# Compressed interaction network over embedding gathers, with top MLP

A Trainium2 kernel in raw Bass, and a series of changes to it. Each change is traced through the code, then its result is given.

The kernel processes 1024 rows in eight tiles of 128: the pool queue gathers 32 embedding rows per example into `emb`, TensorE transposes them into `stage`, and a DRAM scratch copy supplies the `rolled` field chunks. Each tile runs six phases, three interaction layers for two halves of the 16 embedding columns; VectorE and the pool multiply `rolled` by the previous layer into `zd` and `zg`, and TensorE contracts those products into `acc`. ScalarE applies ReLU, VectorE and then `zsum` on TensorE sum over the embedding columns, and the top MLP of tile t - 1 runs between the phases of tile t. A head section builds the first four chunks of tile 0's half 0 by one-hot matmuls, with operands that sit in slots of `zg`. All order across engines comes from counted semaphores, with the thresholds on the products computed from the plans `FIRST` and `STEADY`.

## The inputs

The reference program's inputs, by name, type and shape:

~~~text
dense_ctx: float32 [1024, 16]
ids: int32 [1024, 32]
tbl_0: float32 [1250, 16]
tbl_1: float32 [1000, 16]
tbl_2: float32 [1000, 16]
tbl_3: float32 [1000, 16]
tbl_4: float32 [125000, 16]
tbl_5: float32 [1250, 16]
tbl_6: float32 [12500, 16]
tbl_7: float32 [1000, 16]
tbl_8: float32 [1000, 16]
tbl_9: float32 [12500, 16]
tbl_10: float32 [1000, 16]
tbl_11: float32 [12500, 16]
tbl_12: float32 [12500, 16]
tbl_13: float32 [12500, 16]
tbl_14: float32 [1000, 16]
tbl_15: float32 [1250, 16]
tbl_16: float32 [1000, 16]
tbl_17: float32 [125000, 16]
tbl_18: float32 [1250, 16]
tbl_19: float32 [1000, 16]
tbl_20: float32 [12500, 16]
tbl_21: float32 [12500, 16]
tbl_22: float32 [12500, 16]
tbl_23: float32 [1250, 16]
tbl_24: float32 [125000, 16]
tbl_25: float32 [1000, 16]
tbl_26: float32 [125000, 16]
tbl_27: float32 [1000, 16]
tbl_28: float32 [12500, 16]
tbl_29: float32 [125000, 16]
tbl_30: float32 [1250, 16]
tbl_31: float32 [1000, 16]
W_top1: float32 [208, 512]
b_top1: float32 [512]
W_top2: float32 [512, 256]
b_top2: float32 [256]
W_top3: float32 [256, 1]
L0_rec_W0: float32 [32, 32, 64]
L0_rec_W1: float32 [32, 64, 64]
L0_rec_W2: float32 [32, 64, 64]
~~~

## The kernel

This version passes the check below.

~~~python
from contextlib import ExitStack
import numpy as np
import concourse.bass as bass
from concourse import mybir
F32 = mybir.dt.float32
I32 = mybir.dt.int32
U32 = mybir.dt.uint32
ALU = mybir.AluOpType
ACT = mybir.ActivationFunctionType
AX_X = mybir.AxisListType.X
P = 128
FIELDS = 32
DIM = 16
BATCH = 1024
MAPS = 64
TB = 128
TILES = BATCH // TB
HALF = 512
STREAM = 2 * HALF
COLS = TB * DIM
NCH = FIELDS * MAPS // P
BASES = [1, 5, 9, 13, 0, 2, 3, 4, 6, 7, 8, 10, 11, 12, 14, 15]
L0CH = 4
H1, H2 = 512, 256
DENSE = 16
ZD_ROWS = MAPS + DENSE
PHASES = [(0, 0), (1, 0), (0, 1), (1, 1), (0, 2), (1, 2)]
POOL_CHUNKS = [0, 0, 4, 2, 4, 2]
POOL_CHUNKS_FIRST = [0, 0, 0, 0, 4, 2]
WARM_PRODUCTS = 4
ZD_BUFS = 3
ZG_BUFS = 4
GATHERS_NEXT = {3: 7, 5: 5}
GATHERS_LATER = {9: 2, 11: 18}
DMA_RING = 8192
class Plan:
    def __init__(self, pool_chunks, like=None):
        self.phases = []
        nd = ng = 0
        for p, (_, layer) in enumerate(PHASES):
            n = L0CH if layer == 0 else NCH
            first_pool = n - pool_chunks[p]
            dve = [("dve", nd + i, j, min(2, first_pool - j)) for i, j in enumerate(range(0, first_pool, 2))]
            pool = [("pool", ng + i, j, 1) for i, j in enumerate(range(first_pool, n))]
            order, taken = [], 0
            for i, item in enumerate(dve):
                order.append(item)
                while taken < len(pool) and (taken + 1) * len(dve) <= (i + 1) * (len(pool) + 1):
                    order.append(pool[taken])
                    taken += 1
            self.phases.append((dve, pool, order + pool[taken:]))
            nd += len(dve)
            ng += len(pool)
        self.total = {"dve": nd, "pool": ng}
        self.steady = self.total if like is None else like.total
        self.end = {who: [sum(len(x[k]) for x in self.phases[:p + 1]) for p in range(6)]
                    for k, who in enumerate(("dve", "pool"))}
    def slot(self, who, n):
        bufs = ZD_BUFS if who == "dve" else ZG_BUFS
        return (n + self.steady[who] - self.total[who]) % bufs
STEADY = Plan(POOL_CHUNKS)
FIRST = Plan(POOL_CHUNKS_FIRST, like=STEADY)
def is_first(t):
    return isinstance(t, int) and t == 0
def plan_of(t):
    return FIRST if is_first(t) else STEADY
def count(who, t, n):
    if is_first(t):
        return n
    return STEADY.total[who] * t + (FIRST.total[who] - STEADY.total[who] + n)
def freed_at(who, t, n):
    plan = plan_of(t)
    slot = plan.slot(who, n)
    before = [x for x in range(n) if plan.slot(who, x) == slot]
    if before:
        return count(who, t, before[-1] + 1)
    if is_first(t):
        return None
    last = max(x for x in range(STEADY.total[who]) if STEADY.slot(who, x) == slot)
    return count(who, t, last + 1 - STEADY.total[who])
def build_cin_tower(nc, ids, dense_t, tables, w0a, w0b, w0c, w12, wtop1, btop1, wtop2, btop2, wtop3,
                    eye, eye2, select, out):
    with ExitStack() as ctx:
        def sb(name, shape, dt=F32):
            return ctx.enter_context(nc.sbuf_tensor(name, shape, dt))
        def psum(name, shape):
            return ctx.enter_context(nc.psum_tensor(name, shape, F32))
        def sem(name):
            return ctx.enter_context(nc.semaphore(name))
        rolled = sb("rolled", [P, NCH, COLS])
        zd = sb("zd", [P, ZD_BUFS, 2, STREAM])
        zg = sb("zg", [P, ZG_BUFS, STREAM])
        xk_sb = sb("xk_sb", [P, 2, STREAM])
        relu_ab = sb("relu_ab", [P, 2, HALF])
        x0t = sb("x0t", [P, FIELDS * DIM // P, TB])
        emb = sb("emb", [P, FIELDS * DIM])
        ids_sb = sb("ids_sb", [P, TILES, FIELDS], I32)
        ids_tile = sb("ids_tile", [P, FIELDS], I32)
        w0 = sb("w0", [P, L0CH + 1, MAPS])
        w0rev = sb("w0rev", [P, L0CH, MAPS])
        w12_sb = sb("w12_sb", [P, 2, NCH, MAPS])
        wt1a = sb("wt1a", [P, H1])
        wt1b = sb("wt1b", [ZD_ROWS, H1])
        wt2 = sb("wt2", [P, H1 // P, H2])
        wt3 = sb("wt3", [P, H2 // P])
        bt1 = sb("bt1", [P, H1 // P])
        bt2 = sb("bt2", [P, H2 // P])
        eye_sb = sb("eye_sb", [P, P])
        eye2_sb = sb("eye2_sb", [P, MAPS])
        zpart = sb("zpart", [P, 3, 2, TB])
        z01 = sb("z01", [P, TB])
        z2d = sb("z2d", [ZD_ROWS, TB])
        h1 = sb("h1", [P, H1 // P, TB])
        h2 = sb("h2", [P, H2 // P, TB])
        y_sb = sb("y_sb", [1, TB])
        head_x0 = zg[:, 3, 0:HALF]
        head_select = zg[:, 1:3, :].rearrange("r a c -> r (a c)")[:, 0:(L0CH + 1) * 2 * P].rearrange(
            "r (j h p) -> r j h p", h=2, p=P)
        acc = psum("acc", [P, 2, HALF])
        xk_ps = psum("xk_ps", [P, 2, STREAM])
        stage = psum("stage", [P, FIELDS * DIM // P, TB])
        mlp = psum("mlp", [P, HALF])
        scratch = nc.dram_tensor("x0_scratch", [2, FIELDS, DIM, TB], F32, kind="Internal").ap()
        out_row = out.rearrange("b o -> o b")
        const_in = sem("const_in")
        const_count = 16 * 18
        head_transposed = sem("head_transposed")
        head_x0_ready = sem("head_x0_ready")
        head_picked = sem("head_picked")
        head_rolled = sem("head_rolled")
        w0_zeroed = sem("w0_zeroed")
        w0_ready = sem("w0_ready")
        act_warm = sem("act_warm")
        ids_in = sem("ids_in")
        ids_copied = sem("ids_copied")
        gathered = sem("gathered")
        first_gathered = [sem(f"first_gathered{g}") for g in range(FIELDS * DIM // P)]
        transposed = sem("transposed")
        x0t_ready = sem("x0t_ready")
        base_in = [sem("base_x_in"), sem("base_y_in")]
        base_ps = sem("base_ps")
        squares_ready = sem("squares_ready")
        scratch_in = sem("scratch_in")
        rolled_in = [[sem(f"rolled_{'xy'[s]}{j}_in") for j in range(NCH)] for s in range(2)]
        zd_ready = sem("zd_ready")
        zd_used = sem("zd_used")
        zg_ready = sem("zg_ready")
        zg_used = sem("zg_used")
        xk_ps_ready = sem("xk_ps_ready")
        xk_sb_ready = sem("xk_sb_ready")
        relu_ready = sem("relu_ready")
        reduced = sem("reduced")
        dense_in = sem("dense_in")
        zsum_done = sem("zsum_done")
        zsum_sb = sem("zsum_sb")
        h1_done = sem("h1_done")
        h1_sb = sem("h1_sb")
        h2_done = sem("h2_done")
        h2_sb = sem("h2_sb")
        y_done = sem("y_done")
        y_ready = sem("y_ready")
        out_done = sem("out_done")
        block = ctx.enter_context(nc.Block())
        def twice(x, w):
            return bass.AP(x.tensor, x.offset, [x.ap[0], [0, w], x.ap[-1]])
        def head_bank(j, h):
            if j % 2 == 0:
                return xk_ps[:, 1, h * HALF:(h + 1) * HALF]
            if j == 1:
                return acc[:, h, :]
            return (stage[:, :, :].rearrange("p g b -> p (g b)"), mlp[:, :])[h]
        def wait_rolled(eng, t, s, j):
            if s == 0 and j < L0CH:
                if is_first(t):
                    eng.wait_ge(head_rolled, 2 * (j + 1))
                else:
                    eng.wait_ge(rolled_in[s][j], 16 * t)
            else:
                eng.wait_ge(rolled_in[s][j], 16 * (t + 1))
        @block.sync
        def _(sp):
            def known(value):
                return value if isinstance(value, int) else sp.snap(sp.to_reg(value))
            def at(t):
                return t * TB if isinstance(t, int) else sp.snap(t * TB)
            def load_dense(first):
                sp.dma_start(z2d[MAPS:ZD_ROWS, :], dense_t[:, bass.ds(first, TB)]).then_inc(dense_in, 16)
            def store_y(m):
                first = at(m)
                sp.wait_ge(y_ready, m + 1)
                sp.dma_start(out_row[:, bass.ds(first, TB)], y_sb[:, :]).then_inc(out_done, 16)
            def store_scratch(tiles):
                sp.wait_ge(x0t_ready, tiles)
                for copy in range(2):
                    sp.dma_start(scratch[copy].rearrange("(g f) d b -> (f d) g b", g=x0t.shape[1]),
                                 x0t[:, :, :]).then_inc(scratch_in, 16)
            def rows_from(first, s, step):
                return bass.AP(scratch.tensor, scratch.offset + first * COLS + s * STREAM,
                               [[COLS, FIELDS], [step * COLS, 4], [1, STREAM]])
            def load_base(s):
                sp.dma_start(xk_sb[:, s, :], rows_from(0, s, 0)).then_inc(base_in[s], 16)
            def load_rolled(s, j):
                sp.dma_start(rolled[:, j, s * STREAM:(s + 1) * STREAM],
                             rows_from(BASES[j], s, 1)).then_inc(rolled_in[s][j], 16)
            first = L0CH
            load_order = ([(0, j) for j in range(-1, first)] + [(1, j) for j in range(-1, first)]
                          + [(0, j) for j in range(first, NCH)] + [(1, j) for j in range(first, NCH)])
            sp.dma_start(ids_sb[:, 0, :], ids[0:TB, :]).then_inc(ids_in, 16)
            sp.dma_start(ids_sb[:, 1:, :], ids[TB:, :].rearrange("(t b) f -> b t f", b=TB)).then_inc(ids_in, 16)
            sp.dma_start(eye_sb[:, :], eye).then_inc(const_in, 16)
            sp.dma_start(head_select, select).then_inc(const_in, 16)
            sp.wait_ge(w0_zeroed, 2)
            sp.dma_start(w0[:, 0:L0CH, :], w0a).then_inc(const_in, 16)
            sp.dma_start(w0rev[:, 0:L0CH - 1, :], w0b[:, 0:L0CH - 1, :]).then_inc(const_in, 16)
            for q in range(3):
                sp.dma_start(w0rev[q:P:4, L0CH - 1, :], w0b[q:P:4, L0CH - 1, :]).then_inc(const_in, 16)
            sp.dma_start(w0[0:P:4, L0CH, :], w0c).then_inc(const_in, 16)
            sp.dma_start(w12_sb[:, 0, :, :], w12[0]).then_inc(const_in, 16)
            sp.dma_start(w12_sb[:, 1, :, :], w12[1]).then_inc(const_in, 16)
            sp.dma_start(wt1a[:, :], wtop1[0:P, :]).then_inc(const_in, 16)
            sp.dma_start(wt1b[:, :], wtop1[P:P + ZD_ROWS, :]).then_inc(const_in, 16)
            sp.dma_start(wt2[:, :, :], wtop2.rearrange("(c p) n -> p c n", p=P)).then_inc(const_in, 16)
            sp.dma_start(wt3[:, :], wtop3).then_inc(const_in, 16)
            sp.dma_start(bt1[:, :], btop1).then_inc(const_in, 16)
            sp.dma_start(bt2[:, :], btop2).then_inc(const_in, 16)
            sp.dma_start(eye2_sb[:, :], eye2).then_inc(const_in, 16)
            sp.dma_start(z2d[MAPS:ZD_ROWS, :], dense_t[:, 0:TB]).then_inc(const_in, 16)
            store_scratch(1)
            sp.wait_ge(scratch_in, 32)
            for s, j in load_order:
                if s == 0 and j < L0CH:
                    continue
                if j < 0:
                    load_base(s)
                else:
                    load_rolled(s, j)
            def tile(t, ahead=True):
                if ahead:
                    dve_count, pool_count, x0t_count = (
                        known(count("dve", t, plan_of(t).end["dve"][3])),
                        known(count("pool", t, plan_of(t).end["pool"][3])), known(t + 2))
                    sp.wait_ge(zd_ready, dve_count)
                    sp.wait_ge(zg_ready, pool_count)
                    store_scratch(x0t_count)
                if not is_first(t):
                    first = at(t)
                    sp.wait_ge(h1_done, t)
                    load_dense(first)
                if ahead:
                    freed = {}
                    for s in range(2):
                        dve_items, pool_items, _ = plan_of(t).phases[4 + s]
                        for _, n, j, w in dve_items:
                            for c in range(w):
                                freed[(s, j + c)] = (zd_ready, count("dve", t, n + 1))
                        for _, n, j, _ in pool_items:
                            freed[(s, j)] = (zg_ready, count("pool", t, n + 1))
                    base_free = [known(count("pool", t, plan_of(t).end["pool"][4 + s])) for s in range(2)]
                    sp.wait_ge(scratch_in, 32 * (t + 2))
                    for s, j in load_order:
                        if j < 0:
                            sp.wait_ge(zg_ready, base_free[s])
                            load_base(s)
                        else:
                            sp.wait_ge(*freed[(s, j)])
                            load_rolled(s, j)
                if not is_first(t):
                    store_y(t - 1)
            tile(0)
            with sp.Fori(1, TILES - 2) as t:
                tile(t)
            tile(TILES - 2)
            tile(TILES - 1, ahead=False)
            store_y(TILES - 1)
            sp.wait_ge(out_done, 16 * TILES)
        @block.gpsimd
        def _(pool):
            def gather(index, f, landed=gathered):
                pool.indirect_dma_start(emb[:, f * DIM:(f + 1) * DIM], None, tables[f],
                                        bass.IndirectOffsetOnAxis(index[:, f:f + 1].bitcast(U32), 0)
                                        ).then_inc(landed, 16)
            def product(t, p, n, j):
                s, layer = PHASES[p]
                free = freed_at("pool", t, n)
                if free is not None:
                    pool.wait_ge(zg_used, free)
                if layer == 1 or is_first(t):
                    wait_rolled(pool, t, s, j)
                nc.gpsimd.tensor_tensor(zg[:, plan_of(t).slot("pool", n), :],
                                        rolled[:, j, s * STREAM:(s + 1) * STREAM],
                                        xk_sb[:, s, :], ALU.mult).then_inc(zg_ready, 1)
            pool.wait_ge(ids_in, 32)
            for f in range(FIELDS):
                gather(ids_sb[:, 0, :], f, landed=first_gathered[f * DIM // P])
            pool.wait_ge(transposed, 1)
            pool.wait_ge(head_transposed, 1)
            for f in range(FIELDS):
                gather(ids_sb[:, 1, :], f)
            def tile(t, later=True, following=True):
                plan = plan_of(t)
                start = min(GATHERS_LATER)
                for p in range(2, 6):
                    if plan.phases[p][1]:
                        pool.wait_ge(xk_sb_ready, 16 * t + 4 * (p - 1))
                    for _, n, j, _ in plan.phases[p][1]:
                        place = n + STEADY.total["pool"] - plan.total["pool"]
                        if later and place == start - 1:
                            pool.wait_ge(gathered, 16 * FIELDS * (t + 1))
                        if later and place == start:
                            pool.wait_ge(ids_copied, t + 1)
                            pool.wait_ge(transposed, t + 2)
                        product(t, p, n, j)
                        if later and place == start - 1:
                            nc.gpsimd.tensor_copy(ids_tile[:, :], ids_sb[:, t + 2, :]).then_inc(ids_copied, 1)
                        if following and place in GATHERS_NEXT:
                            done = sum(GATHERS_LATER.values()) + sum(
                                k for x, k in GATHERS_NEXT.items() if x < place)
                            for f in range(done, done + GATHERS_NEXT[place]):
                                gather(ids_tile, f)
                        if later and place in GATHERS_LATER:
                            done = sum(k for x, k in GATHERS_LATER.items() if x < place)
                            for f in range(done, done + GATHERS_LATER[place]):
                                gather(ids_tile, f)
            tile(0, following=False)
            with pool.Fori(1, TILES - 2) as t:
                tile(t)
            tile(TILES - 2, later=False)
            tile(TILES - 1, later=False, following=False)
        @block.vector
        def _(dve):
            nc.vector.memset(w0[:, L0CH, :], 0.0).then_inc(w0_zeroed, 1)
            nc.vector.memset(w0rev[:, L0CH - 1, :], 0.0).then_inc(w0_zeroed, 1)
            dve.wait_ge(const_in, const_count)
            nc.vector.tensor_tensor(w0[:, 0:L0CH, :], w0[:, 0:L0CH, :], w0rev[:, :, :],
                                    ALU.add).then_inc(w0_ready, 1)
            dve.wait_ge(head_transposed, 1)
            nc.vector.tensor_copy(head_x0[:, :], acc[:, 0, :]).then_inc(head_x0_ready, 1)
            def reduce_d(t, p):
                s, layer = PHASES[p]
                dve.wait_ge(relu_ready, 6 * t + (p + 1))
                nc.vector.tensor_reduce(zpart[:, layer, s, :],
                                        relu_ab[:, s, :].rearrange("p (d b) -> p b d", b=TB),
                                        AX_X, ALU.add).then_inc(reduced, 1)
            def tile(t):
                y0, x1, y1, x2, y2 = plan_of(t).end["dve"][0:5]
                reduces = {y0 + 1: (t - 1, 5), x1 + 4: (t, 0), y1: (t, 1), y1 + 3: (t, 2), x2 + 3: (t, 3),
                           y2 + 3: (t, 4)}
                for p, (s, layer) in enumerate(PHASES):
                    if layer == 0:
                        dve.wait_ge(base_ps, 4 * t + 2 * (s + 1))
                        if is_first(t) and s == 0:
                            dve.wait_ge(squares_ready, 1)
                    else:
                        dve.wait_ge(xk_ps_ready, 16 * t + 4 * (p - 1))
                    for _, n, j, w in plan_of(t).phases[p][0]:
                        free = freed_at("dve", t, n)
                        if free is not None:
                            dve.wait_ge(zd_used, free)
                        for c in range(j, j + w):
                            if layer == 0 or (layer == 1 and c >= L0CH):
                                wait_rolled(dve, t, s, c)
                        nc.vector.tensor_tensor(zd[:, plan_of(t).slot("dve", n), 0:w, :],
                                                rolled[:, j:j + w, s * STREAM:(s + 1) * STREAM],
                                                twice(xk_ps[:, s, :], w), ALU.mult).then_inc(zd_ready, 1)
                        if n in reduces and not (is_first(t) and reduces[n][1] == 5):
                            if reduces[n][1] == 0 and not is_first(t):
                                dve.wait_ge(zsum_done, t)
                            reduce_d(*reduces[n])
            tile(0)
            with dve.Fori(1, TILES - 2) as t:
                tile(t)
            tile(TILES - 2)
            tile(TILES - 1)
            reduce_d(TILES - 1, 5)
        @block.scalar
        def _(act):
            def transposes_to_sb(t):
                act.wait_ge(transposed, t + 1)
                if not is_first(t):
                    act.wait_ge(scratch_in, 32 * t)
                nc.scalar.copy(x0t[:, :, :], stage[:, :, :]).then_inc(x0t_ready, 1)
            def base_to_ps(t, s):
                if not is_first(t):
                    act.wait_ge(zd_ready, count("dve", t, STEADY.end["dve"][4 + s] - STEADY.end["dve"][5]))
                act.wait_ge(base_in[s], 16 * (t + s))
                for h in range(2):
                    nc.scalar.copy(xk_ps[:, s, h * HALF:(h + 1) * HALF],
                                   xk_sb[:, s, h * HALF:(h + 1) * HALF]).then_inc(base_ps, 1)
                act.wait_ge(base_ps, 4 * t + 2 * (s + 1))
                nc.scalar.activation(xk_sb[:, s, :], xk_sb[:, s, :], ACT.Square).then_inc(squares_ready, 1)
            def evacuate(t, p):
                s, layer = PHASES[p]
                who, n, _, _ = plan_of(t).phases[p][2][-1]
                act.wait_ge(zd_used if who == "dve" else zg_used, count(who, t, n + 1))
                if layer < 2:
                    for dst, ready in ((xk_ps, xk_ps_ready), (xk_sb, xk_sb_ready)):
                        for h in range(2):
                            for copy in range(2):
                                nc.scalar.activation(
                                    dst[copy * MAPS:(copy + 1) * MAPS, s, h * HALF:(h + 1) * HALF],
                                    acc[h * MAPS:(h + 1) * MAPS, s, :], ACT.Relu).then_inc(ready, 1)
                if not (is_first(t) and p < 2):
                    act.wait_ge(reduced, 6 * t + (p - 1))
                nc.scalar.activation(relu_ab[:, s, :], acc[:, s, :], ACT.Relu).then_inc(relu_ready, 1)
            def zsum_to_sb(m):
                act.wait_ge(zsum_done, m + 1)
                nc.scalar.copy(z01[:, :], mlp[:, 0:TB]).then_inc(zsum_sb, 1)
                nc.scalar.copy(z2d[0:MAPS, :], mlp[0:MAPS, TB:2 * TB]).then_inc(zsum_sb, 1)
            def h1_to_sb(m):
                act.wait_ge(h1_done, m + 1)
                for c in range(H1 // P):
                    nc.scalar.activation(h1[:, c, :], mlp[:, c * TB:(c + 1) * TB], ACT.Relu,
                                         bias=bt1[:, c:c + 1]).then_inc(h1_sb, 1)
            def h2_to_sb(m):
                act.wait_ge(h2_done, m + 1)
                for c in range(H2 // P):
                    nc.scalar.activation(h2[:, c, :], mlp[:, c * TB:(c + 1) * TB], ACT.Relu,
                                         bias=bt2[:, c:c + 1]).then_inc(h2_sb, 1)
            def y_to_sb(m):
                act.wait_ge(y_done, m + 1)
                if not is_first(m):
                    act.wait_ge(out_done, 16 * m)
                nc.scalar.copy(y_sb[:, :], mlp[0:1, 0:TB]).then_inc(y_ready, 1)
            act.wait_ge(const_in, const_count)
            nc.scalar.activation(y_sb[0:1, 0:1], bt1[0:1, 0:1], ACT.Relu).then_inc(act_warm, 1)
            transposes_to_sb(0)
            def head_chunk(j):
                for h in range(2):
                    act.wait_ge(head_picked, 2 * j + h + 1)
                    nc.scalar.copy(rolled[:, j, h * HALF:(h + 1) * HALF], head_bank(j, h)
                                   ).then_inc(head_rolled, 1)
            act.wait_ge(base_ps, 2)
            nc.scalar.activation(xk_sb[:, 0, :], xk_ps[:, 0, :], ACT.Square).then_inc(squares_ready, 1)
            head_chunk(0)
            head_chunk(1)
            head_chunk(2)
            head_chunk(3)
            act.wait_ge(head_rolled, 2 * L0CH)
            act.wait_ge(act_warm, 1)
            def tile(t, ahead=True):
                zero = is_first(t)
                base_to_ps(t, 1)
                evacuate(t, 0)
                evacuate(t, 1)
                if not zero:
                    zsum_to_sb(t - 1)
                evacuate(t, 2)
                if not zero:
                    h1_to_sb(t - 1)
                evacuate(t, 3)
                if ahead:
                    transposes_to_sb(t + 1)
                if not zero:
                    h2_to_sb(t - 1)
                evacuate(t, 4)
                if not zero:
                    y_to_sb(t - 1)
                if ahead:
                    base_to_ps(t + 1, 0)
                evacuate(t, 5)
            tile(0)
            with act.Fori(1, TILES - 2) as t:
                tile(t)
            tile(TILES - 2)
            tile(TILES - 1, ahead=False)
            zsum_to_sb(TILES - 1)
            h1_to_sb(TILES - 1)
            h2_to_sb(TILES - 1)
            y_to_sb(TILES - 1)
        @block.tensor
        def _(pe):
            def transpose(t):
                if not is_first(t):
                    pe.wait_ge(gathered, 16 * FIELDS * t)
                    pe.wait_ge(x0t_ready, t)
                for g in range(FIELDS * DIM // P):
                    if is_first(t):
                        if g == FIELDS * DIM // P - 1:
                            for _ in range(WARM_PRODUCTS):
                                nc.tensor.matmul(mlp[:, :], eye_sb[:, :], w12_sb[:, 0, 0:HALF // MAPS, :],
                                                 start=True, stop=True)
                        pe.wait_ge(first_gathered[g], 16 * P // DIM)
                    last = nc.tensor.transpose(stage[:, g, :], emb[:, g * P:(g + 1) * P], eye_sb[:, :])
                last.then_inc(transposed, 1)
            def phase(t, p):
                s, layer = PHASES[p]
                plan = plan_of(t)
                order = plan.phases[p][2]
                if not (is_first(t) and p < 2):
                    pe.wait_ge(relu_ready, 6 * t + (p - 1))
                for i, (who, n, j, w) in enumerate(order):
                    pe.wait_ge(zd_ready if who == "dve" else zg_ready, count(who, t, n + 1))
                    slot = plan.slot(who, n)
                    for c in range(w):
                        weights = w0[:, j + c, :] if layer == 0 else w12_sb[:, layer - 1, j + c, :]
                        for h in range(2):
                            z = zd[:, slot, c, :] if who == "dve" else zg[:, slot, :]
                            last = nc.tensor.matmul(acc[h * MAPS:(h + 1) * MAPS, s, :], weights,
                                                    z[:, h * HALF:(h + 1) * HALF],
                                                    start=(i == 0 and c == 0),
                                                    stop=(i == len(order) - 1 and c == w - 1))
                    last.then_inc(zd_used if who == "dve" else zg_used, 1)
                    if layer == 0 and i == 0:
                        pe.wait_ge(squares_ready, 2 * t + (s + 1))
                        for h in range(2):
                            nc.tensor.matmul(acc[h * MAPS:(h + 1) * MAPS, s, :], w0[:, L0CH, :],
                                             xk_sb[:, s, h * HALF:(h + 1) * HALF], start=False, stop=False)
            def zsum(m):
                pe.wait_ge(reduced, 6 * (m + 1))
                if not is_first(m):
                    pe.wait_ge(y_ready, m)
                for dst, layer in ((mlp[0:MAPS, 0:TB], 0), (mlp[MAPS:P, 0:TB], 1), (mlp[0:MAPS, TB:2 * TB], 2)):
                    for s in range(2):
                        last = nc.tensor.matmul(dst, eye2_sb[:, :], zpart[:, layer, s, :],
                                                start=(s == 0), stop=(s == 1))
                last.then_inc(zsum_done, 1)
            def mlp1(m):
                pe.wait_ge(zsum_sb, 2 * (m + 1))
                if not is_first(m):
                    pe.wait_ge(dense_in, 16 * m)
                for c in range(H1 // P):
                    dst = mlp[:, c * TB:(c + 1) * TB]
                    nc.tensor.matmul(dst, wt1a[:, c * P:(c + 1) * P], z01[:, :], start=True, stop=False)
                    last = nc.tensor.matmul(dst, wt1b[:, c * P:(c + 1) * P], z2d[:, :], start=False, stop=True)
                last.then_inc(h1_done, 1)
            def mlp2(m):
                pe.wait_ge(h1_sb, 4 * (m + 1))
                for c in range(H2 // P):
                    for k in range(H1 // P):
                        last = nc.tensor.matmul(mlp[:, c * TB:(c + 1) * TB], wt2[:, k, c * P:(c + 1) * P],
                                                h1[:, k, :], start=(k == 0), stop=(k == H1 // P - 1))
                last.then_inc(h2_done, 1)
            def mlp3(m):
                pe.wait_ge(h2_sb, 2 * (m + 1))
                for k in range(H2 // P):
                    last = nc.tensor.matmul(mlp[0:1, 0:TB], wt3[:, k:k + 1], h2[:, k, :],
                                            start=(k == 0), stop=(k == H2 // P - 1))
                last.then_inc(y_done, 1)
            pe.wait_ge(const_in, const_count)
            transpose(0)
            for d in range(4):
                last = nc.tensor.transpose(acc[:, 0, d * TB:(d + 1) * TB], emb[:, d:FIELDS * DIM:4], eye_sb[:, :])
            last.then_inc(head_transposed, 1)
            pe.wait_ge(head_x0_ready, 1)
            for h in range(2):
                nc.tensor.matmul(xk_ps[:, 0, h * HALF:(h + 1) * HALF], head_select[:, L0CH, h, :],
                                 head_x0[:, :], start=True, stop=True).then_inc(base_ps, 1)
            for j in range(L0CH):
                if j == 2:
                    pe.wait_ge(head_rolled, 2)
                if j == 3:
                    pe.wait_ge(x0t_ready, 1)
                for h in range(2):
                    nc.tensor.matmul(head_bank(j, h), head_select[:, j, h, :], head_x0[:, :],
                                     start=True, stop=True).then_inc(head_picked, 1)
            pe.wait_ge(w0_ready, 1)
            pe.wait_ge(head_rolled, 4)
            def tile(t, ahead=True):
                zero = is_first(t)
                phase(t, 0)
                phase(t, 1)
                if not zero:
                    zsum(t - 1)
                phase(t, 2)
                if not zero:
                    mlp1(t - 1)
                phase(t, 3)
                if ahead:
                    transpose(t + 1)
                if not zero:
                    mlp2(t - 1)
                phase(t, 4)
                if not zero:
                    mlp3(t - 1)
                phase(t, 5)
            tile(0)
            with pe.Fori(1, TILES - 2) as t:
                tile(t)
            tile(TILES - 2)
            tile(TILES - 1, ahead=False)
            zsum(TILES - 1)
            mlp1(TILES - 1)
            mlp2(TILES - 1)
            mlp3(TILES - 1)
def layout(inputs):
    p = np.arange(P)
    base = np.array(BASES)
    m = (base[:, None] + p[None, :] % 4 + p[None, :] // 4) % FIELDS
    h = np.broadcast_to(p % MAPS, m.shape)
    w12 = np.stack([np.asarray(inputs[f"L0_rec_W{n}"])[m, h].transpose(1, 0, 2) for n in (1, 2)])
    W0 = np.asarray(inputs["L0_rec_W0"])
    h0 = np.broadcast_to(p // 4, m.shape)
    w0a = W0[m, h0].transpose(1, 0, 2)[:, 0:L0CH]
    w0b = W0[h0, m].transpose(1, 0, 2)[:, 0:L0CH]
    w0c = W0[np.arange(FIELDS), np.arange(FIELDS)]
    fields = np.concatenate([m[0:L0CH], h0[0:1]])[:, None, :]
    select = (4 * fields + np.arange(2)[:, None] == p[:, None, None, None]).astype(np.float32)
    return {
        "ids": np.asarray(inputs["ids"]),
        "dense_t": np.asarray(inputs["dense_ctx"]).T,
        **{f"tbl_{f}": np.asarray(inputs[f"tbl_{f}"]) for f in range(FIELDS)},
        "w0a": w0a, "w0b": w0b, "w0c": w0c, "w12": w12,
        "wtop1": np.asarray(inputs["W_top1"]), "btop1": np.asarray(inputs["b_top1"]).reshape(-1, P).T,
        "wtop2": np.asarray(inputs["W_top2"]), "btop2": np.asarray(inputs["b_top2"]).reshape(-1, P).T,
        "wtop3": np.asarray(inputs["W_top3"]).reshape(-1, P).T,
        "select": select,
        "eye": np.eye(P, dtype=np.float32), "eye2": np.tile(np.eye(MAPS, dtype=np.float32), (2, 1)),
    }
def kernel(**inputs):
    from concourse import bacc
    from concourse.bass_utils import run_bass_kernel_spmd
    arrays = {f"{k}_in": np.ascontiguousarray(v) for k, v in layout(inputs).items()}
    nc = bacc.Bacc("TRN2", target_bir_lowering=False, num_devices=1,
                   dynamic_dma_scratch_size=DMA_RING)
    aps = {k[:-3]: nc.dram_tensor(k, v.shape, mybir.dt.from_np(v.dtype), kind="ExternalInput").ap()
           for k, v in arrays.items()}
    out = nc.dram_tensor("y_out", (BATCH, 1), F32, kind="ExternalOutput").ap()
    tables = [aps.pop(f"tbl_{f}") for f in range(FIELDS)]
    build_cin_tower(nc, tables=tables, out=out, **aps)
    r = run_bass_kernel_spmd(nc, [arrays], core_ids=[0])
    return r.results[0]["y_out"]
~~~

## The check

Each version is built for the chip and then run in the instruction-level simulator with its race detector on. The run must end, and the outputs must be finite and agree with the reference within bounds. A version can fail by a data race (a PSUM bank conflict among them), a semaphore race, a deadlock, NaN or inf, wrong values, a read of memory that it has not written, or a refusal by the build. The simulator fills memory that was never written with NaN and refuses most reads of bytes that still belong to an earlier tile.

## Change 1, to the kernel above

~~~diff
--- before.py
+++ after.py
@@ -113,9 +113,8 @@
         h1 = sb("h1", [P, H1 // P, TB])
         h2 = sb("h2", [P, H2 // P, TB])
         y_sb = sb("y_sb", [1, TB])
-        head_x0 = zg[:, 3, 0:HALF]
-        head_select = zg[:, 1:3, :].rearrange("r a c -> r (a c)")[:, 0:(L0CH + 1) * 2 * P].rearrange(
-            "r (j h p) -> r j h p", h=2, p=P)
+        head_x0 = zg[0:FIELDS, 3, :]
+        head_select = zg[0:FIELDS, 2, 0:(L0CH + 1) * P].rearrange("m (j p) -> m j p", p=P)
         acc = psum("acc", [P, 2, HALF])
         xk_ps = psum("xk_ps", [P, 2, STREAM])
         stage = psum("stage", [P, FIELDS * DIM // P, TB])
@@ -293,7 +292,7 @@
             for f in range(FIELDS):
                 gather(ids_sb[:, 0, :], f, landed=first_gathered[f * DIM // P])
             pool.wait_ge(transposed, 1)
-            pool.wait_ge(head_transposed, 1)
+            pool.wait_ge(head_transposed, 2)
             for f in range(FIELDS):
                 gather(ids_sb[:, 1, :], f)
             def tile(t, later=True, following=True):
@@ -333,8 +332,10 @@
             dve.wait_ge(const_in, const_count)
             nc.vector.tensor_tensor(w0[:, 0:L0CH, :], w0[:, 0:L0CH, :], w0rev[:, :, :],
                                     ALU.add).then_inc(w0_ready, 1)
-            dve.wait_ge(head_transposed, 1)
-            nc.vector.tensor_copy(head_x0[:, :], acc[:, 0, :]).then_inc(head_x0_ready, 1)
+            for h in range(2):
+                dve.wait_ge(head_transposed, h + 1)
+                nc.vector.tensor_copy(head_x0[:, h * HALF:(h + 1) * HALF], acc[0:FIELDS, h, :]
+                                      ).then_inc(head_x0_ready, 1)
             def reduce_d(t, p):
                 s, layer = PHASES[p]
                 dve.wait_ge(relu_ready, 6 * t + (p + 1))
@@ -536,23 +537,29 @@
                     last = nc.tensor.matmul(mlp[0:1, 0:TB], wt3[:, k:k + 1], h2[:, k, :],
                                             start=(k == 0), stop=(k == H2 // P - 1))
                 last.then_inc(y_done, 1)
+            def pick(dst, j, h):
+                for q in range(2):
+                    last = nc.tensor.matmul(dst[q * MAPS:(q + 1) * MAPS, :],
+                                            head_select[:, j, q * MAPS:(q + 1) * MAPS],
+                                            head_x0[:, h * HALF:(h + 1) * HALF], start=True, stop=True)
+                return last
             pe.wait_ge(const_in, const_count)
             transpose(0)
-            for d in range(4):
-                last = nc.tensor.transpose(acc[:, 0, d * TB:(d + 1) * TB], emb[:, d:FIELDS * DIM:4], eye_sb[:, :])
-            last.then_inc(head_transposed, 1)
-            pe.wait_ge(head_x0_ready, 1)
             for h in range(2):
-                nc.tensor.matmul(xk_ps[:, 0, h * HALF:(h + 1) * HALF], head_select[:, L0CH, h, :],
-                                 head_x0[:, :], start=True, stop=True).then_inc(base_ps, 1)
+                for i in range(4):
+                    last = nc.tensor.transpose(acc[0:FIELDS, h, i * TB:(i + 1) * TB],
+                                               emb[:, 4 * h + i:FIELDS * DIM:DIM], eye_sb[:, :])
+                last.then_inc(head_transposed, 1)
+            for h in range(2):
+                pe.wait_ge(head_x0_ready, h + 1)
+                pick(xk_ps[:, 0, h * HALF:(h + 1) * HALF], L0CH, h).then_inc(base_ps, 1)
             for j in range(L0CH):
                 if j == 2:
                     pe.wait_ge(head_rolled, 2)
                 if j == 3:
                     pe.wait_ge(x0t_ready, 1)
                 for h in range(2):
-                    nc.tensor.matmul(head_bank(j, h), head_select[:, j, h, :], head_x0[:, :],
-                                     start=True, stop=True).then_inc(head_picked, 1)
+                    pick(head_bank(j, h), j, h).then_inc(head_picked, 1)
             pe.wait_ge(w0_ready, 1)
             pe.wait_ge(head_rolled, 4)
             def tile(t, ahead=True):
@@ -593,8 +600,8 @@
     w0a = W0[m, h0].transpose(1, 0, 2)[:, 0:L0CH]
     w0b = W0[h0, m].transpose(1, 0, 2)[:, 0:L0CH]
     w0c = W0[np.arange(FIELDS), np.arange(FIELDS)]
-    fields = np.concatenate([m[0:L0CH], h0[0:1]])[:, None, :]
-    select = (4 * fields + np.arange(2)[:, None] == p[:, None, None, None]).astype(np.float32)
+    fields = np.concatenate([m[0:L0CH], h0[0:1]])
+    select = (fields[None, :, :] == np.arange(FIELDS)[:, None, None]).astype(np.float32)
     return {
         "ids": np.asarray(inputs["ids"]),
         "dense_t": np.asarray(inputs["dense_ctx"]).T,
~~~

The change rebuilds the head's field selection on 32 partitions: two groups of four transposes fill `acc[0:FIELDS, h, :]`, `head_x0` takes both halves, and each `pick` issues two 64-partition matmuls. Two things are to be checked: whether `pick` gives every row of its destination the right field and `d` columns, and whether each `head_transposed` and `head_x0_ready` count covers all accesses to `emb` and `acc` it guards.

`emb[:, 4 * h + i:FIELDS * DIM:DIM]` takes 32 columns, one per field, all with d = 4h + i; transposed, field f becomes row f of `acc[0:FIELDS, h, :]`. The two copies lay d 0 to 7 along the 1024 columns of `head_x0`. `select` is 1 only where `fields[j, p]` equals the row index, so row q·64 + r of a `pick` is the row of that partition's field, for the four d of half h. For j below `L0CH` the field is base + p//4 + p%4 modulo 32, and for j = `L0CH` it is p//4, which is what `rows_from` loads with step 1 and step 0. The two q cover partitions 0-63 and 64-127, with no quadrant in common, so neither `start=True` disturbs the other.

The fourth transpose of a group increments `head_transposed`. The Trainium skill's page "TensorE: Matmul & The Clock Gate" states that matmuls complete in program order, so h + 1 covers bank h, and the pool's 2 covers all eight reads of `emb`. VectorE is a FIFO, so `head_x0_ready` at 2, reached before the j loop, means both banks were read before `head_bank(1, h)` overwrites `acc`.

Verdict: it passes the check.

Result: the version passed the check.

## Change 2, on top of change 1

~~~diff
--- before.py
+++ after.py
@@ -27,7 +27,6 @@
 PHASES = [(0, 0), (1, 0), (0, 1), (1, 1), (0, 2), (1, 2)]
 POOL_CHUNKS = [0, 0, 4, 2, 4, 2]
 POOL_CHUNKS_FIRST = [0, 0, 0, 0, 4, 2]
-WARM_PRODUCTS = 4
 ZD_BUFS = 3
 ZG_BUFS = 4
 GATHERS_NEXT = {3: 7, 5: 5}
@@ -133,7 +132,6 @@
         ids_in = sem("ids_in")
         ids_copied = sem("ids_copied")
         gathered = sem("gathered")
-        first_gathered = [sem(f"first_gathered{g}") for g in range(FIELDS * DIM // P)]
         transposed = sem("transposed")
         x0t_ready = sem("x0t_ready")
         base_in = [sem("base_x_in"), sem("base_y_in")]
@@ -274,10 +272,10 @@
             sp.wait_ge(out_done, 16 * TILES)
         @block.gpsimd
         def _(pool):
-            def gather(index, f, landed=gathered):
+            def gather(index, f):
                 pool.indirect_dma_start(emb[:, f * DIM:(f + 1) * DIM], None, tables[f],
                                         bass.IndirectOffsetOnAxis(index[:, f:f + 1].bitcast(U32), 0)
-                                        ).then_inc(landed, 16)
+                                        ).then_inc(gathered, 16)
             def product(t, p, n, j):
                 s, layer = PHASES[p]
                 free = freed_at("pool", t, n)
@@ -290,7 +288,7 @@
                                         xk_sb[:, s, :], ALU.mult).then_inc(zg_ready, 1)
             pool.wait_ge(ids_in, 32)
             for f in range(FIELDS):
-                gather(ids_sb[:, 0, :], f, landed=first_gathered[f * DIM // P])
+                gather(ids_sb[:, 0, :], f)
             pool.wait_ge(transposed, 1)
             pool.wait_ge(head_transposed, 2)
             for f in range(FIELDS):
@@ -304,7 +302,7 @@
                     for _, n, j, _ in plan.phases[p][1]:
                         place = n + STEADY.total["pool"] - plan.total["pool"]
                         if later and place == start - 1:
-                            pool.wait_ge(gathered, 16 * FIELDS * (t + 1))
+                            pool.wait_ge(gathered, 16 * FIELDS * (t + 2))
                         if later and place == start:
                             pool.wait_ge(ids_copied, t + 1)
                             pool.wait_ge(transposed, t + 2)
@@ -471,16 +469,10 @@
         @block.tensor
         def _(pe):
             def transpose(t):
+                pe.wait_ge(gathered, 16 * FIELDS * (t + 1))
                 if not is_first(t):
-                    pe.wait_ge(gathered, 16 * FIELDS * t)
                     pe.wait_ge(x0t_ready, t)
                 for g in range(FIELDS * DIM // P):
-                    if is_first(t):
-                        if g == FIELDS * DIM // P - 1:
-                            for _ in range(WARM_PRODUCTS):
-                                nc.tensor.matmul(mlp[:, :], eye_sb[:, :], w12_sb[:, 0, 0:HALF // MAPS, :],
-                                                 start=True, stop=True)
-                        pe.wait_ge(first_gathered[g], 16 * P // DIM)
                     last = nc.tensor.transpose(stage[:, g, :], emb[:, g * P:(g + 1) * P], eye_sb[:, :])
                 last.then_inc(transposed, 1)
             def phase(t, p):
~~~

The change removes the `first_gathered` semaphores and the warm matmuls, counts all gathers on `gathered`, and raises both waits on it by one tile's worth. Two things are to be checked: whether `transpose(t)` waits for exactly the gathers that fill `emb` for tile `t`, and whether the pool's `16 * FIELDS * (t + 2)` is reached by gathers already issued, the last readers of `ids_tile` among them.

Tile 0's 32 gathers bring `gathered` to 512; tile 1's follow `pool.wait_ge(transposed, 1)` and bring it to 1024. Gathers for tile t + 2 start behind `pool.wait_ge(transposed, t + 2)`, so while `transpose(t)` is pending, only the 32(t + 1) gathers of tiles 0 to t have been issued. The threshold 512(t + 1) is their whole sum, so each has posted its full 16, which the Trainium skill's page "DMA: Bandwidth & Descriptors" gives as the sign that data has landed. The dropped matmuls wrote `mlp`, which `head_bank(3, 1)` fills with `start=True` before ScalarE reads it.

`start` is 9, so the pool's wait is at place 8. At t = 0, 64 gathers precede it: 1024 = 512·2. Each `tile` with `later` adds 20 gathers at places 9 and 11, and the next adds 12 at places 3 and 5, so t = 1 has 64 + 20 + 12 = 96, or 1536 = 512·3; the sum is 32(t + 2) throughout. Those 12 are the last readers of `ids_tile` and are in the sum, so `tensor_copy` overwrites ids already used.

Verdict: it passes the check.

Result: the version passed the check.

## Change 3, on top of change 1

~~~diff
--- before.py
+++ after.py
@@ -304,7 +304,7 @@
                     for _, n, j, _ in plan.phases[p][1]:
                         place = n + STEADY.total["pool"] - plan.total["pool"]
                         if later and place == start - 1:
-                            pool.wait_ge(gathered, 16 * FIELDS * (t + 1))
+                            pool.wait_ge(gathered, 16 * FIELDS * (t + 2))
                         if later and place == start:
                             pool.wait_ge(ids_copied, t + 1)
                             pool.wait_ge(transposed, t + 2)
~~~

The change raises the pool's wait on `gathered` before the product at place `start - 1` from `16 * FIELDS * (t + 1)` to `16 * FIELDS * (t + 2)`. Two things are to be checked: whether the gathers issued on `gathered` before that wait add up to the new threshold, and whether the wait lets `tensor_copy` overwrite `ids_tile` only after the gathers that read it have landed.

Tile 0's 32 gathers increment the `first_gathered` semaphores, so `gather(ids_sb[:, 1, :], f)` is the first use of `gathered`: 32 · 16 = 512. In `tile(0)` the six pool products have places 6 to 11; `following=False` skips `GATHERS_NEXT`, and `GATHERS_LATER` begins at place 9. Before place 8, `start - 1`, `gathered` can therefore reach 512, while t = 0 now asks for 1024.

The missing increments would come from gathers behind place 9, on the same queue as the blocked wait. Place 8 is n = 2, so `zg_ready` stays at 2. The order of `phase(0, 4)` is dve 20, 21, pool 0, dve 22, pool 1, dve 23, pool 2, and there the PE waits for the third pool product. VectorE fills its three `zd` slots with items 24 to 26 and stops at 27, ScalarE waits in `evacuate(0, 4)` for the phase's last item, and `load_base(0)` waits for four pool products.

`tensor_copy` into `ids_tile` stands after the same wait, so it overwrites nothing early; it is never reached, and every queue is stopped.

Verdict: it deadlocks.

Result: the version deadlocked.

~~~text
DeadlockException: Deadlock detected!
simulate(): machine quiescent with 47 timeline(s) still parked — deadlock:
  core 0 I-1097: parked on SemWait { wait: SyncWait { sync_type: semaphore, id: 155, ant_name: Some("zd_used"), wait_mode: sem_ge_imm, wait_value: Some(25), wait_reg: None }, receive_overhead_ns: 7 }
  core 0 I-1099: parked on DeviceAcquire { device: Engine { engine: DVE, component: WAIT_STAGE }, role: OTHER, parts: DeviceParts { mask: 65535, mode: 0 } }
  core 0 I-1101: parked on DeviceAcquire { device: Engine { engine: DVE, component: WAIT_STAGE }, role: OTHER, parts: DeviceParts { mask: 65535, mode: 0 } }
  core 0 I-1103: parked on DeviceAcquire { device: Engine { engine: DVE, component: WAIT_STAGE }, role: OTHER, parts: DeviceParts { mask: 65535, mode: 0 } }
[cut]
~~~
